# A change to a kernel

A Trainium2 kernel in raw Bass. Each change is traced through the code before it is run; then its result is given, and at the end why.

## The inputs

From the reference program:

~~~python
kernel_name = 'mk_flamingo_gated_d1_seqx_r8_8afc83'
~~~

The reference program's inputs, by name, type and shape:

~~~text
x: float32 [32, 56, 128]
ctx_1024: float32 [32, 1500, 128]
g_xattn: float32 [1]
g_ffn: float32 [1]
L0_xattn_Wq: float32 [128, 128]
L0_xattn_bq: float32 [128]
L0_xattn_Wk: float32 [128, 128]
L0_xattn_bk: float32 [128]
L0_xattn_Wv: float32 [128, 128]
L0_xattn_bv: float32 [128]
L0_xattn_Wo: float32 [128, 128]
L0_xattn_bo: float32 [128]
L0_ffn_router_w: float32 [160, 128]
L0_ffn_expert_bias: float32 [160]
L0_ffn_w_gate: float32 [160, 64, 128]
L0_ffn_w_down: float32 [160, 128, 64]
L0_ffn_w_gate_shared: float32 [64, 128]
L0_ffn_w_down_shared: float32 [128, 64]
~~~

## The kernel

This version passes the check below. Parts that the changes do not touch are left out, as marked.

~~~python
import concourse.bass as bass
from concourse import mybir
from contextlib import ExitStack
def flamingo_gated_block(nc, x, ctx, g_xattn, g_ffn, Wq, bq, Wk, bk, Wv, bv, Wo, bo,
                         router_w, expert_bias, w_gate, w_down, w_gate_shared, w_down_shared, out):
    fp32 = mybir.dt.float32
    fp16 = mybir.dt.float16
    ALU = mybir.AluOpType
    ACT = mybir.ActivationFunctionType
    AX = mybir.AxisListType
    B, T, D = x.shape
    C = ctx.shape[1]
    H = 16
    d = D // H
    E, I, _ = w_gate.shape
# ... lines 16 to 20 left out
    N = B * T
    PT = 2 * T
    NP = B // 2
    HT = H * T
    KT = 12
    KP = C // KT
    NCH = 3
    CK = C // NCH
    TPC = KT // NCH
    MT = HT // 128
    HG = 4
    GC = HT // HG
# ... lines 33 to 36 left out
    NTC = 4
    TC = N // NTC
    PPC = NP // NTC
    EP = E // 2
# ... lines 41 to 51 left out
    LOGITS_AT = {(B + 1, 1): (0, 1), (B + 1, 2): (2, 3)}
    PROB_AT, TOP_AT, COMB_AT = (B + 1, 3), (B + 1, 4), (B + 1, 8)
    COMBT_AT = {(B + 1, 11): 0, (B + 2, 0): 1, (B + 2, 1): 2}
    stk = ExitStack()
    with stk:
        def sb(name, shape, dt=fp32):
            return stk.enter_context(nc.sbuf_tensor(name, shape, dt))
        def sem(name):
            return stk.enter_context(nc.semaphore(name))
# ... lines 61 to 67 stand in the diff
        wqT = sb("wqT", [D, D])
        woT = sb("woT", [D, D])
        wk_hi = sb("wk_hi", [D, D], fp16)
        wk_lo = sb("wk_lo", [D, D], fp16)
        wv_hi = sb("wv_hi", [D, D], fp16)
        wv_lo = sb("wv_lo", [D, D], fp16)
        wo_m = sb("wo_m", [128, 4, D])
# ... lines 75 to 87 left out
        q_hi = sb("q_hi", [D, N], fp16)
        q_lo = sb("q_lo", [D, N], fp16)
        q_stk = sb("q_stk", [128, HG, N], fp16)
        ctx_in = sb("ctx_in", [KP, 2, KT, D])
        ctT = sb("ctT", [D, 2, 2, C], fp16)
        kparts = sb("kparts", [D, 2, 2, C], fp16)
# ... lines 94 to 100 stand in the diff
        p_exp = sb("p_exp", [128, PR, HT])
        o_raw = sb("o_raw", [128, OC])
        rec = sb("rec", [PT, 2, 4])
        rec_wide = sb("rec_wide", [PT, 2, 128])
        o_nrm = sb("o_nrm", [128, 4, 2, T])
        w_in = sb("w_in", [128, WPP, 2, 128])
        w_out = sb("w_out", [128, WPP, 4, 128], fp16)
        w_ring = sb("w_ring", [128, WR, 4, 128], fp16)
# ... lines 109 to 141 left out
        bank = [stk.enter_context(nc.psum_tensor(f"bank{i}", [128, 512], fp32)) for i in range(8)]
        ST = [bank[0], bank[1]]
        SM = [bank[2], bank[3]]
        OB = bank[4]
        PJ = [bank[5], bank[6]]
        EB = bank[7]
        SH = bank[4]
        YB = [bank[0], bank[1], bank[2], bank[3]]
        ZB = [bank[4], bank[5], bank[6], bank[7]]
        TOKB = [PJ[1], PJ[1], PJ[1], bank[2]]
        LGB = [bank[2], bank[3], bank[5], bank[6], bank[3], bank[0]]
        CTB = [bank[2], bank[3], bank[5], bank[6], bank[2], bank[3], bank[1], bank[2]]
        names = """consts weights_in bias_in small_in late_in x_in x_rest wp_tr wp_cp wp_lo
            ln_sub ln_sq ln_var ln_root table_loaded ln_done xn_tr xn_cp bqs_made gates_made bv_made
            q_mm q_hi_done q_lo_done q_rows wo_rows cv_mm constant_made pre_done sh_tr sh_cp sh_lo o_cleared
            t_done ct_hi ct_lo kp_done k_hi_done k_lo_done vp_done v_copied qblk_made qst_made
            sm_done sm_maxed neg_made neg_tr neg_copied st_done exp_done pv_done o_copied den_done rec_done wide_done spread_done
            nrm_done op_done x2_done w_tr w_hi_done w_lo_done
            xf_cp xh_cp xl_cp lg_mm lg_biased prob_done top_done comb_done cb_tr cb_cp c_stored
            z_done s_done h_done hh_done hl_done dn_done y_cp y_tr fin_done stored dve_chain""".split()
        S = {name: sem(name) for name in names}
        (consts, weights_in, bias_in, small_in, late_in, x_in, x_rest, wp_tr, wp_cp, wp_lo,
         ln_sub, ln_sq, ln_var, ln_root, table_loaded, ln_done, xn_tr, xn_cp, bqs_made, gates_made, bv_made,
         q_mm, q_hi_done, q_lo_done, q_rows, wo_rows, cv_mm, constant_made, pre_done, sh_tr, sh_cp, sh_lo, o_cleared,
         t_done, ct_hi, ct_lo, kp_done, k_hi_done, k_lo_done, vp_done, v_copied, qblk_made, qst_made,
         sm_done, sm_maxed, neg_made, neg_tr, neg_copied, st_done, exp_done, pv_done, o_copied, den_done, rec_done, wide_done, spread_done,
         nrm_done, op_done, x2_done, w_tr, w_hi_done, w_lo_done,
         xf_cp, xh_cp, xl_cp, lg_mm, lg_biased, prob_done, top_done, comb_done, cb_tr, cb_cp, c_stored,
         z_done, s_done, h_done, hh_done, hl_done, dn_done, y_cp, y_tr, fin_done, stored, dve_chain) = \
            [S[name] for name in names]
        ctx_here = [sem(f"ctx_here{i}") for i in range(2)]
        kst_here = [sem(f"kst_here{i}") for i in range(2)]
        row_here = [sem(f"row_here{i}") for i in range(2)]
        w_here = [sem(f"w_here{i}") for i in range(WPP)]
# ... lines 176 to 184 stand in the diff
        def num(hu):
            return hu[0] * 2 + hu[1]
        def on(step, n):
            return not isinstance(step[0], int) or 0 <= num(step) - n < B
        def until(eng, s, value):
            if not isinstance(value, int) or value > 0:
                eng.wait_ge(s, value)
        def attention(eng, body, loop_to=B, before={}):
            for s in range(4):
                if s in before:
                    before[s]()
                body((s // 2, s % 2))
            with eng.Fori(2, loop_to // 2) as h:
                body((h, 0))
                body((h, 1))
            for s in range(loop_to, B + 3):
                body((s // 2, s % 2))
        def aside(step, k, *stages):
            for at, stage in stages:
                if isinstance(step[0], int) and (num(step), k) == at:
# ... lines 205 to 211 stand in the diff
        def pj(step, kind, c):
            return PJ[(step[1] + 3 * c + "TKV".index(kind)) % 2]
        def row(ap):
            return ap.rearrange("(a n) -> a n", a=1)
# ... lines 216 to 219 left out
        def _(sp):
            def load_x(p0, p1, here):
                for b in range(2):
                    sp.dma_start(xt[b * T:(b + 1) * T, p0:p1, :],
                                 x.rearrange("(n b) t c -> b t n c", b=2)[b, :, p0:p1, :]).then_inc(here, 16)
# ... lines 225 to 229 left out
            sp.dma_start(ctx_in[:, 0, :, :], ctx[0].rearrange("(p j) c -> p j c", j=KT)).then_inc(ctx_here[0], 16)
            load_x(*REST, x_rest)
            sp.dma_start(bo_b[:, :], row(bo).to_broadcast([PT, D])).then_inc(small_in, 16)
            sp.dma_start(eb_b[:, :], row(expert_bias).to_broadcast([PT, E])).then_inc(small_in, 16)
            for n, g in enumerate((g_xattn, g_ffn)):
                sp.dma_start(g_raw[:, n:n + 1], row(g).to_broadcast([PT, 1])).then_inc(small_in, 16)
            sp.dma_start(ctx_in[:, 1, :, :], ctx[1].rearrange("(p j) c -> p j c", j=KT)).then_inc(ctx_here[1], 16)
# ... lines 237 to 259 stand in the diff
                    read, made = (b - 1) * (2 * KT), b * NCH + NCH
                    if not isinstance(h, int):
                        read, made = sp.to_reg(read), sp.to_reg(made)
# ... lines 263 to 285 stand in the diff
                sp.dma_start(w_ring[:, n, :, :], w_scratch[n]).then_inc(ring_here[n], 16)
            def weights_of(n, q, t0=0, t1=N):
                for a in range(2):
                    src = c_scratch[n:n + 1, a, t0:t1] if isinstance(n, int) else \
                        c_scratch[bass.ds(n, 1)].rearrange("o a t -> o (a t)")[:, a * N:(a + 1) * N]
                    sp.dma_start(c_ring[q][a * I:(a + 1) * I, t0:t1], src.to_broadcast([I, t1 - t0]))\
                      .then_inc(c_here[q], 16)
            for c0, c1 in ((0, NTC - 1), (NTC - 1, NTC)):
# ... lines 294 to 297 left out
                sp.wait_ge(pv_done, B * KT)
                sp.wait_ge(c_stored, 16 * c1)
# ... lines 300 to 310 left out
            for c in range(NTC):
                sp.wait_ge(fin_done, c + 1)
                for b in range(2):
                    sp.dma_start(out.rearrange("(n b) t c -> b t n c", b=2)[b, :, c * PPC:(c + 1) * PPC, :],
                                 xc[b * T:(b + 1) * T, c * PPC:(c + 1) * PPC, :]).then_inc(stored, 16)
            sp.wait_ge(stored, 16 * 2 * NTC)
        @block.gpsimd
        def _(pool):
            made = [0]
            def const(ins):
                made[0] += 1
                ins.then_inc(consts, 1)
                pool.wait_ge(consts, made[0])
# ... lines 324 to 327 left out
            def load_pair(step):
                for _, i in PREP_AT[step[1]]:
# ... lines 330 to 333 left out
                    pool.dma_start(w_in[:, i, 1, :].rearrange("p (e c) -> p e c", e=2),
                                   down_pairs[bass.ds(h * WPP + i, 1)].rearrange("a h e c -> h (a e) c"))\
                        .then_inc(w_here[i], 16)
            load_pair((0, 0))
            const(pool.memset(head_mask[:, :], 1.0))
            const(pool.affine_select(out=head_mask[:, :], in_=head_mask[:, :], compare_op=ALU.is_ge, fill=0.0,
                                     base=0, pattern=[[-d, H]], channel_multiplier=1))
# ... lines 341 to 348 stand in the diff
            assert made[0] == MASKS
            def store_pair(step):
                for _, i in PREP_AT[step[1]]:
                    h = step[0]
                    pool.wait_ge(w_hi_done, h * WPP + (i + 1))
                    pool.wait_ge(w_lo_done, h * WPP + (i + 1))
                    pool.dma_start(w_scratch[bass.ds(h * WPP + i, 1)].rearrange("a p b c -> p (a b) c"), w_out[:, i, :, :])\
                        .then_inc(w_stored[i], 16)
# ... lines 357 to 365 stand in the diff
                pool.wait_ge(ln_sub, 2)
                pool.tensor_tensor(xt[:, :, :], xt[:, :, :], bo_b[:, :].unsqueeze(1).to_broadcast([PT, NP, D]),
                                   ALU.add).then_inc(pre_done, 1)
            pool.wait_ge(q_hi_done, 1)
            def body(step):
                if on(step, 0):
                    h, u = step
                    b = num(step)
                    until(pool, sm_done, (b - 1) * (MT * NCH))
                    pool.tensor_tensor(q_blk[:, u, :, :],
                                       q_hi[:, bass.ds(b * T, T)].unsqueeze(1).to_broadcast([D, H, T]),
                                       head_mask[:, :].unsqueeze(2).to_broadcast([D, H, T]), ALU.mult)\
                        .then_inc(qblk_made, 1)
                if on(step, 1):
                    store_pair(back(step, 1))
                if on(step, -1):
                    load_pair(back(step, -1))
                if on(step, 1):
# ... lines 384 to 395 stand in the diff
                act.wait_ge(ln_sub, n)
                act.activation(sq, xc[:, p0:p1, :], ACT.Square).then_inc(ln_sq, 1)
            def load_root_table(n, sq, some):
                act.activation(sq[:, 0, 0:1], some, ACT.Sqrt).then_inc(table_loaded, 1)
                act.wait_ge(table_loaded, 1 if n == 1 else 2)
            def root(n, p0, p1):
                act.wait_ge(ln_var, n)
                act.activation(stat[:, 3, p0:p1], stat[:, 2, p0:p1], ACT.Sqrt).then_inc(ln_root, 1)
            def query_tokens(c0, c1):
                for c in range(c0, c1):
                    act.wait_ge(xn_tr, c + 1)
                    act.activation(xnT[:, c * TC:(c + 1) * TC], bank[c][:, 0:TC], ACT.Copy).then_inc(xn_cp, 1)
            def queries(c0, c1):
                for c in range(c0, c1):
                    act.wait_ge(q_mm, c + 1)
                    act.activation(q_hi[:, c * TC:(c + 1) * TC], bank[c][:, 0:TC],
                                   ACT.Identity, bias=bqs[:, 0:1], scale=QSCALE).then_inc(q_hi_done, 1)
            act.wait_ge(o_cleared, 2)
            load_root_table(1, sq_first, ones_d[0:PT, 0:1])
            square(1, sq_first, *FIRST)
            for n, w in enumerate((wqT, wk_hi, wv_hi, woT)):
                act.wait_ge(wp_tr, n + 1)
                act.activation(w[:, :], bank[n][:, 0:D], ACT.Copy).then_inc(wp_cp, 1)
# ... lines 419 to 424 left out
            def gates_and_shared():
                act.wait_ge(small_in, 16 * NSMALL)
                act.activation(tg[:, :], g_raw[:, :], ACT.Tanh).then_inc(gates_made, 1)
                act.wait_ge(cv_mm, 1)
                act.wait_ge(sh_tr, 3)
                act.activation(sg[:, 0, :], SH[:, 0:I], ACT.Copy).then_inc(sh_cp, 1)
                act.activation(sd[:, 0, :], SH[0:I, I:I + D], ACT.Copy).then_inc(sh_cp, 1)
                act.activation(rT[:, :], SH[:, I + D:I + D + E], ACT.Copy).then_inc(sh_cp, 1)
                act.wait_ge(consts, V_ONES)
            def body(step):
                for k in range(KT):
                    j, bt, there = tile_at(step, k, 0)
                    for f in range(2):
                        if there:
                            b = num(bt)
                            act.wait_ge(st_done, b * (2 * KT) + (2 * j + f + 1))
# ... lines 441 to 458 left out
            def tokens(c):
                act.wait_ge(xn_tr, NTC + c + 1)
                if c == 0:
                    act.wait_ge(qblk_made, B)
                act.activation(q_hi[:, c * TC:(c + 1) * TC], TOKB[c][:, 0:TC], ACT.Copy).then_inc(xh_cp, 1)
            def sigmoid(n, p0, p1):
                act.wait_ge(lg_biased, (p1 + 2) // 3)
                act.activation(prob[:, p0:p1, :], prob[:, p0:p1, :], ACT.Sigmoid).then_inc(prob_done, 1)
            def weights_out(c):
                if c == 0:
                    act.wait_ge(qst_made, B)
# ... lines 470 to 473 left out
            def values(bt, bank_v, c):
                u = bt[1]
                b = num(bt)
                act.wait_ge(vp_done, b * NCH + (c + 1))
# ... lines 478 to 485 left out
            def expert_weights(step, k):
                h, u = step
                for at, i in PREP_AT[u]:
                    if at == k and on(step, 0):
                        act.wait_ge(w_tr, h * WPP + (i + 1))
                        if not isinstance(h, int) or h > 0:
                            act.wait_ge(w_stored[i], h * 16)
                        act.activation(w_out[:, i, 0:4:2, :], EB[:, 0:256].rearrange("p (a b) -> p a b", a=2),
                                       ACT.Copy).then_inc(w_hi_done, 1)
            def evacuate(step, k):
                if k < 0 and on(step, 2):
                    b = num(back(step, 2))
# ... lines 498 to 504 stand in the diff
                    act.wait_ge(rec_done, b + 1)
                    act.activation(rec_wide[:, :, :].rearrange("p a (s r) -> p a s r", r=32),
                                   rec[:, :, :].unsqueeze(3).to_broadcast([PT, 2, 4, 32]), ACT.Copy)\
                       .then_inc(wide_done, 1)
                if k >= 0 and on(step, 0):
                    h, u = step
                    b = num(step)
                    c = k // TPC
                    if k % TPC == 0:
                        act.wait_ge(t_done, b * NCH + (c + 1))
                        act.activation(ctT[:, u, 0, c * CK:(c + 1) * CK], pj(step, "T", c)[:, 0:CK],
                                       ACT.Copy).then_inc(ct_hi, 1)
                    if k % TPC == 2:
                        act.wait_ge(kp_done, b * NCH + (c + 1))
# ... lines 519 to 525 stand in the diff
            load_root_table(4, sq_late, stat[:, 2, 0:1])
            square(4, sq_late, *LATE)
            root(4, *LATE)
            tokens(NTC - 1)
            sigmoid(2, *LATE)
            for t in range(NTC):
                act.wait_ge(z_done, t + 1)
                act.activation(h_f[0:I, t, :], ZB[t][0:I, 0:TC], ACT.Silu).then_inc(s_done, 1)
# ... lines 534 to 536 left out
            def silu(n, t, first=False):
# ... lines 538 to 541 left out
                act.activation(s_act[:, t % 2, :], ZB[t][:, 0:TC], ACT.Silu).then_inc(s_done, 1)
# ... lines 543 to 560 left out
            for c in range(NTC):
                act.wait_ge(dn_done, EP * NTC + (c + 1))
                act.activation(xnT[:, c * TC:(c + 1) * TC], YB[c][:, 0:TC], ACT.Copy).then_inc(y_cp, 1)
        @block.vector
        def _(dve):
# ... lines 566 to 571 left out
            v.memset(wo_m[:, :, :], 0.0).then_inc(o_cleared, 1)
            v.memset(ones_d[:, :], 1.0).then_inc(o_cleared, 1)
            def centre(p0, p1):
                link(v.reduce_sum(stat[:, 0, p0:p1], xt[:, p0:p1, :], axis=AX.X))
                link(v.tensor_scalar(stat[:, 1, p0:p1], stat[:, 0, p0:p1], -1.0 / D, None, ALU.mult))
                v.tensor_tensor(xc[:, p0:p1, :], xt[:, p0:p1, :],
                                stat[:, 1, p0:p1].unsqueeze(2).to_broadcast([PT, p1 - p0, D]),
                                ALU.add).then_inc(ln_sub, 1)
# ... lines 580 to 584 left out
            def scale(n, p0, p1):
                dve.wait_ge(ln_root, n)
                link(v.reciprocal(stat[:, 4, p0:p1], stat[:, 3, p0:p1]))
                v.tensor_tensor(xc[:, p0:p1, :], xc[:, p0:p1, :],
                                stat[:, 4, p0:p1].unsqueeze(2).to_broadcast([PT, p1 - p0, D]),
                                ALU.mult).then_inc(ln_done, 1)
            def queries(c0, c1):
                for c in range(c0, c1):
                    dve.wait_ge(q_hi_done, c + 1)
                    if c:
                        dve.wait_ge(q_lo_done, c)
                    link(v.tensor_scalar(q_tmp, bank[c][:, 0:TC], QSCALE, bqs[:, 0:1], ALU.mult, ALU.add))
                    v.tensor_tensor(q_lo[:, c * TC:(c + 1) * TC], q_tmp, q_hi[:, c * TC:(c + 1) * TC],
                                    ALU.subtract).then_inc(q_lo_done, 1)
# ... lines 599 to 601 left out
            for n, (lo, hi) in enumerate(((wk_lo, wk_hi), (wv_lo, wv_hi))):
                dve.wait_ge(wp_cp, n + 2)
# ... lines 604 to 608 left out
            dve.wait_ge(o_cleared, 2)
            v.tensor_scalar(bv_rep[:, :], ones_d[:, :], bvc[:, 0:1], None, ALU.mult).then_inc(bv_made, 1)
# ... lines 611 to 613 left out
            def constant_term():
                dve.wait_ge(small_in, 16 * NSMALL)
                dve.wait_ge(cv_mm, 1)
                dve.wait_ge(sh_cp, 3)
                link(v.tensor_tensor(bo_b[:, :], SH[0:PT, I + D + E:I + 2 * D + E], bo_b[:, :], ALU.add))
                dve.wait_ge(gates_made, 1)
                v.tensor_scalar(bo_b[:, :], bo_b[:, :], tg[:, 0:1], None, ALU.mult).then_inc(constant_made, 1)
                v.tensor_tensor(sg[:, 1, :], SH[:, 0:I], sg[:, 0, :], ALU.subtract).then_inc(sh_lo, 1)
                v.tensor_tensor(sd[:, 1, :], SH[0:I, I:I + D], sd[:, 0, :], ALU.subtract).then_inc(sh_lo, 1)
            def maxima(step, i):
                b = num(back(step, 1))
# ... lines 625 to 631 stand in the diff
                    for i in chunks_at(k, 0) if on(step, 1) else []:
                        maxima(step, i)
                    evacuate(step, k - 1)
                    if on(step, 3) and k == LAG:
                        b = num(back(step, 3))
                        dve.wait_ge(pv_done, b * KT + KT)
# ... lines 638 to 642 left out
                    if on(step, 1) and k == NEG_AT - 1:
                        b = num(back(step, 1))
                        dve.wait_ge(sm_maxed, b * (MT * NCH) + MT * NCH)
# ... lines 646 to 648 left out
                    aside(step, k, (CENTRE_REST_AT, centre_rest), (VAR_REST_AT, lambda: variance(2, sq_rest, *REST)),
                          (SCALE_REST_AT, lambda: scale(2, *REST)), (Q_REST_AT, lambda: queries(1, NTC)),
                          (CONSTANT_AT, constant_term),
                          (CENTRE_AT, lambda: centre(*EARLY)), (VAR_AT, lambda: variance(3, sq_early, *EARLY)),
                          (SCALE_AT, lambda: scale(3, *EARLY)),
                          *((at, lambda c=c: tokens(c)) for at, c in TOKENS_AT.items()),
                          *((at, lambda g=g: biased(g)) for at, g in LOGITS_AT.items()),
                          (TOP_AT, lambda: largest(1, *EARLY)), (COMB_AT, lambda: router_weights(*EARLY)))
            def tokens(c):
                if c == 0:
                    dve.wait_ge(q_rows, QROWS)
                dve.wait_ge(xh_cp, c + 1)
                cols = slice(c * TC, (c + 1) * TC)
                v.tensor_copy(xnT[:, cols], TOKB[c][:, 0:TC]).then_inc(xf_cp, 1)
                v.tensor_tensor(q_lo[:, cols], TOKB[c][:, 0:TC], q_hi[:, cols], ALU.subtract).then_inc(xl_cp, 1)
            def biased(groups):
                for q in groups:
# ... lines 666 to 672 stand in the diff
                                    eb_b[:, :].unsqueeze(1).to_broadcast([PT, n, E]), ALU.add).then_inc(lg_biased, 1)
            def largest(g, p0, p1):
                dve.wait_ge(prob_done, g)
                for n in range(p0, p1):
                    v.max(top[:, n, :], prob[:, n, :]).then_inc(top_done, 1)
                for n in range(p0, p1):
                    dve.wait_ge(top_done, 2 * p0 + (n - p0 + 1))
                    v.match_replace(comb[:, n, :], top[:, n, :], prob[:, n, :], 0.0).then_inc(top_done, 1)
            def router_weights(p0, p1):
# ... lines 682 to 685 left out
                dve.wait_ge(top_done, 2 * p1)
# ... lines 687 to 697 left out
            def evacuate(step, k):
                c = k // TPC
                if on(step, 3) and k == OUT_AT and back(step, 3)[1] == 1:
                    h = back(step, 3)[0]
                    dve.wait_ge(op_done, h + 1)
                    if isinstance(h, int) and h == 0:
                        dve.wait_ge(pre_done, 1)
                    v.scalar_tensor_tensor(out=xt[:, bass.ds(h, 1), :], in0=EB[0:PT, 0:D].unsqueeze(1),
                                           scalar=tg[:, 0:1], in1=xt[:, bass.ds(h, 1), :],
                                           op0=ALU.mult, op1=ALU.add).then_inc(x2_done, 1)
                if k >= 0 and on(step, 0):
                    h, u = step
                    b = num(step)
                    if k % TPC == 0:
                        dve.wait_ge(ct_hi, b * NCH + (c + 1))
                        v.tensor_tensor(ctT[:, u, 1, c * CK:(c + 1) * CK], pj(step, "T", c)[:, 0:CK],
                                        ctT[:, u, 0, c * CK:(c + 1) * CK], ALU.subtract).then_inc(ct_lo, 1)
                    if k % TPC == 2:
                        dve.wait_ge(k_hi_done, b * NCH + (c + 1))
                        v.scalar_tensor_tensor(out=kparts[:, u, 1, c * CK:(c + 1) * CK],
                                               in0=pj(step, "K", c)[:, 0:CK], scalar=bkc[:, 0:1],
                                               in1=kparts[:, u, 0, c * CK:(c + 1) * CK],
                                               op0=ALU.add, op1=ALU.subtract).then_inc(k_lo_done, 1)
# ... lines 721 to 725 left out
                if on(step, 3) and k == SPREAD_AT:
# ... lines 727 to 731 left out
                    v.tensor_tensor(o_nrm[:, :, u, :], EB[:, 0:OC].rearrange("p (n t) -> p n t", t=T),
                                    o_raw[:, :].rearrange("p (n t) -> p n t", t=T), ALU.mult).then_inc(nrm_done, 1)
# ... lines 734 to 778 left out
            for c in range(NTC):
                dve.wait_ge(y_tr, c + 1)
                v.scalar_tensor_tensor(out=xc[:, c * PPC:(c + 1) * PPC, :],
                                       in0=bank[4 + c][0:PT, :].rearrange("p (n c) -> p n c", c=D),
                                       scalar=tg[:, 1:2], in1=xt[:, c * PPC:(c + 1) * PPC, :],
                                       op0=ALU.mult, op1=ALU.add).then_inc(fin_done, 1)
        @block.tensor
        def _(pe):
            pe.wait_ge(consts, IDENT)
# ... lines 788 to 790 left out
            def transpose_tokens(c, bank_c):
                for i in range(PPC):
                    last = pe.transpose(bank_c[:, i * PT:(i + 1) * PT], xc[:, c * PPC + i, :], ident[0:PT, 0:PT])
                last.then_inc(xn_tr, 1)
            pe.wait_ge(wp_cp, 4)
# ... lines 796 to 800 left out
            def queries(c0, c1):
                for c in range(c0, c1):
                    pe.wait_ge(xn_cp, c + 1)
                    pe.matmul(bank[c][:, 0:TC], wqT[:, :], xnT[:, c * TC:(c + 1) * TC], start=True, stop=True)\
                      .then_inc(q_mm, 1)
            query_tokens(1, 0, 1)
            queries(0, 1)
            def shared_and_router():
                pe.wait_ge(late_in, 16 * 3)
                pe.transpose(SH[:, 0:I], sh_raw[0:I, 0, :], ident[0:I, 0:I]).then_inc(sh_tr, 1)
                pe.transpose(SH[0:I, I:I + D], sh_raw[:, 1, 0:I], ident[:, :]).then_inc(sh_tr, 1)
                for a in range(2):
                    last = pe.transpose(SH[:, I + D + a * (E // 2):I + D + (a + 1) * (E // 2)], r_raw[:, a, :],
                                        ident[0:E // 2, 0:E // 2])
                last.then_inc(sh_tr, 1)
                pe.wait_ge(bv_made, 1)
                pe.matmul(SH[0:PT, I + D + E:I + 2 * D + E], bv_rep[:, :], woT[:, :], start=True, stop=True)\
                  .then_inc(cv_mm, 1)
                pe.wait_ge(q_hi_done, NTC)
                pe.wait_ge(q_lo_done, NTC)
                pe.wait_ge(consts, MASKS)
            def bank_free():
                pe.wait_ge(consts, K_ONES)
                pe.wait_ge(sh_cp, 3)
                pe.wait_ge(sh_lo, 2)
                pe.wait_ge(constant_made, 1)
                pe.wait_ge(wo_rows, 16 * H)
            def value_product(bt, j):
                h, u = bt
                b = num(bt)
                pe.wait_ge(exp_done, b * (2 * KT) + (2 * j + 2))
                if j % TPC == 0:
                    pe.wait_ge(v_copied, b * NCH + (j // TPC + 1))
                if j == 0:
                    until(pe, o_copied, b)
                for g in range(VG):
                    at, w = (0, VC) if g < 4 else (VC, T)
                    src = VC * g if g < 4 else 4 * VC + T * (g - 4)
                    last = pe.matmul(OB[32 * (g % 4):32 * (g % 4) + 32, at:at + w],
                                     v_sb[0:KP, u, j, g, :], p_exp[0:KP, j % PR, src:src + w],
                                     start=(j == 0 and g < 4), stop=(j == KT - 1), skip_group_check=True)
                last.then_inc(pv_done, 1)
            def scores(bt, j, f):
# ... lines 844 to 880 stand in the diff
                        h, u = step
                        b = num(step)
                        if k % TPC == 0:
                            if c == 0:
                                pe.wait_ge(ctx_here[u], h * 16 + 16)
                            until(pe, k_hi_done, b * NCH + c)
                            until(pe, k_lo_done, b * NCH + c)
                            for i in range(TPC):
                                last = pe.transpose(pj(step, "T", c)[:, i * KP:(i + 1) * KP],
                                                    ctx_in[:, u, c * TPC + i, :], ident[0:KP, 0:KP])
                            last.then_inc(t_done, 1)
                        if k % TPC == 2:
                            pe.wait_ge(ct_lo, b * NCH + (c + 1))
                            until(pe, v_copied, (b - 1) * NCH + c)
                            for i, (w, part) in enumerate(((wk_hi, 0), (wk_lo, 0), (wk_hi, 1))):
                                last = pe.matmul(pj(step, "K", c)[:, 0:CK], w[:, :],
                                                 ctT[:, u, part, c * CK:(c + 1) * CK], start=(i == 0), stop=(i == 2))
                            last.then_inc(kp_done, 1)
                    if on(step, 1) and k % TPC == 3:
                        u = back(step, 1)[1]
                        b = num(back(step, 1))
                        if on(step, 0):
                            pe.wait_ge(ct_lo, (b + 1) * NCH + (c + 1))
                        else:
                            pe.wait_ge(k_lo_done, (b + 1) * NCH)
                            pe.wait_ge(v_copied, b * NCH + c)
                        for i in range(TPC):
                            cols = slice((c * TPC + i) * KP, (c * TPC + i + 1) * KP)
                            for n, (part, w) in enumerate(((0, wv_hi), (0, wv_lo), (1, wv_hi))):
                                last = pe.matmul(pj(step, "V", c)[0:KP, i * D:(i + 1) * D], ctT[:, u, part, cols],
                                                 w[:, :], start=(n == 0), stop=(n == 2))
                        last.then_inc(vp_done, 1)
                    if on(step, 0):
                        h, u = step
                        for n, (at, i) in enumerate(PREP_AT[u]):
                            if at == k:
# ... lines 917 to 920 left out
                                if at > SPREAD_AT and on(step, 3):
                                    pe.wait_ge(nrm_done, num(back(step, 3)) + 1)
                                for a in range(2):
                                    last = pe.transpose(EB[:, a * 128:(a + 1) * 128], w_in[:, i, a, :], ident[:, :])
                                last.then_inc(w_tr, 1)
                    if on(step, 3) and k == DEN_AT:
# ... lines 927 to 930 left out
                        else:
                            pe.wait_ge(neg_copied, min(num(back(step, 1)), B))
# ... lines 933 to 935 left out
                        for a in range(2):
                            last = pe.matmul(EB[0:PT, 4 * a:4 * a + 4], o_raw[:, a * PT:(a + 1) * PT], den_pick[:, :],
                                             start=True, stop=True)
                        last.then_inc(den_done, 1)
                    if on(step, 3) and k == SPREAD_AT:
                        pe.wait_ge(wide_done, num(back(step, 3)) + 1)
                        for a in range(2):
                            last = pe.matmul(EB[:, a * PT:(a + 1) * PT], rec_wide[:, a, :], ident[0:PT, 0:PT],
                                             start=True, stop=True)
                        last.then_inc(spread_done, 1)
                    if on(step, 3) and k == OUT_AT and back(step, 3)[1] == 1:
# ... lines 947 to 950 left out
                        for n in range(4):
                            last = pe.matmul(EB[0:PT, 0:D], o_nrm[:, n, :, :].rearrange("p a t -> p (a t)"),
                                             wo_m[:, n, :], start=(n == 0), stop=(n == 3))
                        last.then_inc(op_done, 1)
                    if on(step, 1) and k == NEG_AT:
# ... lines 956 to 958 left out
                        if on(step, 3):
                            pe.wait_ge(nrm_done, num(back(step, 3)) + 1)
# ... lines 961 to 981 left out
            def logits(groups):
                for q in groups:
# ... lines 984 to 993 left out
                    for i in range(n):
                        last = pe.matmul(LGB[q][0:PT, i * E:(i + 1) * E],
                                         xnT[:, (3 * q + i) * PT:(3 * q + i + 1) * PT], rT[:, :], start=True, stop=True)
                    last.then_inc(lg_mm, 1)
            def weights_out(c):
# ... lines 999 to 1005 left out
                for a in range(2):
                    for i in range(PPC):
                        last = pe.transpose(CTB[2 * c + a][0:EP, i * PT:(i + 1) * PT],
# ... lines 1009 to 1015 left out
            def shared_up(t):
                for i, (a, b) in enumerate(hilo):
                    last = pe.matmul(ZB[t][0:I, 0:TC], sg[:, a, :], xparts[b][:, t * TC:(t + 1) * TC],
                                     start=(i == 0), stop=(i == 2))
                last.then_inc(z_done, 1)
            def up(m, t, q):
                pe.wait_ge(s_done, m - (NTC - 1))
                for j, (a, b) in enumerate(hilo):
                    last = pe.matmul(ZB[t][:, 0:TC], w_ring[:, q, a, :], xparts[b][:, t * TC:(t + 1) * TC],
# ... lines 1025 to 1042 left out
            def down(n, t, q, shared=False, end=False):
                pe.wait_ge(hl_done, n * NTC + (NTC + t + 1))
                for i, (a, b) in enumerate(hilo):
                    rows = slice(0, I if shared else 128)
                    w = sd[:, a, :] if shared else w_ring[:, q, 2 + a, :]
                    last = pe.matmul(YB[t][:, 0:TC], w, hparts[b][rows, t, :], start=(shared and i == 0),
# ... lines 1049 to 1064 left out
            def finish(c):
                pe.wait_ge(y_cp, c + 1)
                for i in range(PPC):
                    last = pe.transpose(bank[4 + c][0:PT, i * D:(i + 1) * D],
# ... lines 1069 to 1097 left out
~~~

## The check

Each version is built for the chip and then run in the instruction-level simulator with its race detector on. The run must end, and the outputs must be finite and agree with the reference within bounds. A version can fail by a data race, a semaphore race, a deadlock, NaN or inf, wrong values, a read of memory that it has not written, or a refusal by the build. The simulator fills memory that was never written with NaN and refuses most reads of bytes that still belong to an earlier tile.

## Change 1, to the kernel above

~~~diff
--- before.py
+++ after.py
@@ -61,7 +61,9 @@
         ident = sb("ident", [128, 128])
         ident16 = sb("ident16", [128, 128], fp16)
         head_mask = sb("head_mask", [128, H], fp16)
-        stack_mask = sb("stack_mask", [96, HG], fp16)
+        stack_mask = sb("stack_mask", [128, 2], fp16)
+        quad_mask = sb("quad_mask", [128, 4], fp16)
+        oct_mask = sb("oct_mask", [128, 8], fp16)
         den_pick = sb("den_pick", [128, 4])
         ones_d = sb("ones_d", [D, PT])
         w_raw = sb("w_raw", [128, 4, D])
@@ -94,7 +96,7 @@
         k_stk = sb("k_stk", [128, 2, HG, C], fp16)
         v_sb = sb("v_sb", [128, 2, KT, VG, 32])
         q_blk = sb("q_blk", [D, 2, H, T], fp16)
-        q_st = sb("q_st", [128, 2, HG, HG, T], fp16)
+        q_st = sb("q_st", [128, 2, HG, 2, T], fp16)
         part_max = sb("part_max", [128, MT, NCH])
         neg_max = sb("neg_max", [128, MT], fp16)
         neg_row = sb("neg_row", [MT, 128], fp16)
@@ -176,9 +178,17 @@
         w_stored = [sem(f"w_stored{i}") for i in range(WPP)]
         c_here = [sem(f"c_here{i}") for i in range(WR)]
         ring_here = [sem(f"ring_here{i}") for i in range(WR)]
-        IDENT, MASKS, V_ONES, K_ONES = 2, 11, 12, 13
+        IDENT, MASKS, V_ONES, K_ONES = 2, 12, 13, 14
         NSMALL = 4
-        QROWS = 2 * 16 * 3 * HG
+        HR = 16
+        KROWS = 16 * 2 * 3 * HG
+        QFIRST, QROWS = KROWS, 2 * KROWS
+        UPPER, LOWER = (64, 128), (0, 64)
+        MAXIMA = []
+        for c in range(NCH):
+            MAXIMA += [(m, c) for n in range(NCH) for m in (NCH + 1 + n, n)]
+            if c < NCH - 1:
+                MAXIMA += [(NCH, c)] if c == 0 else [(NCH, c), (NCH, c + 1)]
         def back(hu, n):
             v = hu[1] - n
             return (hu[0] + v // 2, v % 2)
@@ -205,7 +215,11 @@
                     stage()
         def chunks_at(k, place):
             i = 2 * k + place
-            return [i] if i < MT * NCH else []
+            if k < NCH:
+                return [i]
+            if k == NCH:
+                return [i] if place == 0 else []
+            return [i - 1] if i - 1 < MT * NCH else []
         def tile_at(step, k, late):
             j = k - LAG - late
             return (j, back(step, 2), on(step, 2)) if j >= 0 else (j + KT, back(step, 3), on(step, 3))
@@ -237,23 +251,34 @@
             sp.dma_start(sh_raw[0:I, 0, :], w_gate_shared).then_inc(late_in, 16)
             sp.dma_start(sh_raw[:, 1, 0:I], w_down_shared).then_inc(late_in, 16)
             sp.dma_start(r_raw[:, :, :], router_w.rearrange("(a p) h -> p a h", a=2)).then_inc(late_in, 16)
-            def stack_queries(c0, c1):
+            def stack_queries(c0, c1, parts):
                 sp.wait_ge(q_hi_done, c1)
                 sp.wait_ge(q_lo_done, c1)
                 cols = slice(c0 * TC, c1 * TC)
-                for g in range(HG):
-                    for r, part in enumerate((q_hi, q_lo, q_hi)):
-                        sp.dma_start(q_stk[32 * r:32 * r + 32, g, cols], part[32 * g:32 * g + 32, cols])\
-                          .then_inc(q_rows, 16)
-            stack_queries(0, 1)
-            sp.wait_ge(wp_cp, 4)
-            sp.wait_ge(o_cleared, 1)
-            for h in range(H):
-                g, c = (h // 3, h % 3) if h < 12 else (h - 12, 3)
-                p0 = 32 * g + (d * c if c < 3 else 0)
-                sp.dma_start(wo_m[p0:p0 + d, c, :], woT[d * h:d * h + d, :]).then_inc(wo_rows, 16)
-            stack_queries(1, NTC)
+                for r in parts:
+                    for f in range(2):
+                        for g in range(HG):
+                            p0 = 64 * f + HR * r
+                            sp.dma_start(q_stk[p0:p0 + HR, g, cols],
+                                         (q_hi, q_lo, q_hi)[r][64 * f + HR * g:64 * f + HR * g + HR, cols])\
+                              .then_inc(q_rows, 16)
+            stack_queries(0, 1, (0, 1, 2))
+            def output_rows():
+                sp.wait_ge(wp_cp, 4)
+                sp.wait_ge(o_cleared, 1)
+                for h in range(H):
+                    g, c = (h // 3, h % 3) if h < 12 else (h - 12, 3)
+                    p0 = 32 * g + (d * c if c < 3 else 0)
+                    sp.dma_start(wo_m[p0:p0 + d, c, :], woT[d * h:d * h + d, :]).then_inc(wo_rows, 16)
+            def load_ctx(step):
+                if on(step, -1) and not (isinstance(step[0], int) and num(step) < 1):
+                    h, u = back(step, -1)
+                    b = num((h, u))
+                    sp.wait_ge(t_done, (b - 1) * NCH)
+                    sp.dma_start(ctx_in[:, u, :, :], ctx[bass.ds(b, 1)].rearrange("a (p j) c -> p (a j) c", j=KT))\
+                      .then_inc(ctx_here[u], 16)
             def body(step):
+                load_ctx(step)
                 if on(step, 1):
                     h, u = back(step, 1)
                     b = num((h, u))
@@ -263,23 +288,25 @@
                     until(sp, st_done, read)
                     sp.wait_ge(k_lo_done, made)
                     for g in range(HG):
-                        for r, part in enumerate((0, 0, 1)):
-                            sp.dma_start(k_stk[32 * r:32 * r + 32, u, g, :], kparts[32 * g:32 * g + 32, u, part, :])\
-                              .then_inc(kst_here[u], 16)
-                if on(step, -1) and not (isinstance(step[0], int) and num(step) < 1):
-                    h, u = back(step, -1)
-                    b = num((h, u))
-                    sp.wait_ge(t_done, (b - 1) * NCH)
-                    sp.dma_start(ctx_in[:, u, :, :], ctx[bass.ds(b, 1)].rearrange("a (p j) c -> p (a j) c", j=KT))\
-                      .then_inc(ctx_here[u], 16)
+                        for f in range(2):
+                            for r, part in enumerate((0, 0, 1)):
+                                p0 = 64 * f + HR * r
+                                sp.dma_start(k_stk[p0:p0 + HR, u, g, :],
+                                             kparts[64 * f + HR * g:64 * f + HR * g + HR, u, part, :])\
+                                  .then_inc(kst_here[u], 16)
+                if isinstance(step[0], int) and 1 <= num(step) < 4:
+                    stack_queries(1, NTC, (num(step) - 1,))
                 if on(step, 1):
                     u = back(step, 1)[1]
                     b = num(back(step, 1))
                     sp.wait_ge(qst_made, b + 1)
                     sp.wait_ge(neg_copied, b + 1)
-                    sp.dma_start(q_st[96:97, u, :, :, :].rearrange("p a b c -> p (a b c)"), neg_row[:, :])\
-                      .then_inc(row_here[u], 16)
-            attention(sp, body, B - 2)
+                    for p0, c0, tiles, cols in ((3 * HR, 0, (0, 3), (0, 128)), (3 * HR, 384, (3, 4), (0, 64)),
+                                                (64 + 3 * HR, 0, (3, 4), (64, 128)), (64 + 3 * HR, 64, (4, 7), (0, 128))):
+                        n = (tiles[1] - tiles[0]) * (cols[1] - cols[0])
+                        sp.dma_start(q_st[p0:p0 + 1, u, :, :, :].rearrange("p a b c -> p (a b c)")[:, c0:c0 + n],
+                                     neg_row[slice(*tiles), slice(*cols)]).then_inc(row_here[u], 16)
+            attention(sp, body, B - 2, {1: output_rows})
             for i in range(WPP):
                 sp.wait_ge(w_stored[i], 16 * (B // 2))
             for n in range(WR):
@@ -341,8 +368,10 @@
             const(pool.affine_select(out=head_mask[:, :], in_=head_mask[:, :], compare_op=ALU.is_ge, fill=0.0,
                                      base=d - 1, pattern=[[d, H]], channel_multiplier=-1))
             const(pool.tensor_copy(ident16[:, :], ident[:, :]))
-            for r in range(3):
-                const(pool.tensor_copy(stack_mask[32 * r:32 * r + 32, :], head_mask[32 * r:32 * r + 32, 4 * r:4 * r + 4]))
+            for f in range(2):
+                const(pool.tensor_copy(oct_mask[64 * f:64 * f + 64, :], head_mask[64 * f:64 * f + 64, 8 * f:8 * f + 8]))
+            const(pool.tensor_tensor(quad_mask[:, :], oct_mask[:, 0:4], oct_mask[:, 4:8], ALU.add))
+            const(pool.tensor_tensor(stack_mask[:, :], quad_mask[:, 0:2], quad_mask[:, 2:4], ALU.add))
             const(pool.memset(den_pick[:, :], 0.0))
             const(pool.affine_select(out=den_pick[:, :], in_=den_pick[:, :], compare_op=ALU.not_equal, fill=1.0,
                                      base=3 * d, pattern=[[32, 4]], channel_multiplier=-1))
@@ -357,9 +386,11 @@
             def ones():
                 const(pool.memset(v_sb[:, :, :, :, :], 1.0))
                 assert made[0] == V_ONES
-                const(pool.memset(k_stk[96:97, :, :, :], 1.0))
+                const(pool.memset(k_stk[:, :, :, :], 1.0))
                 assert made[0] == K_ONES
                 pool.wait_ge(q_hi_done, NTC)
+                pool.wait_ge(q_rows, QFIRST)
+            def all_rows():
                 pool.wait_ge(q_rows, QROWS)
             def add_constant():
                 pool.wait_ge(constant_made, 1)
@@ -384,12 +415,12 @@
                     h, u = back(step, 1)
                     b = num((h, u))
                     until(pool, st_done, (b - 1) * (2 * KT))
-                    for g in range(HG):
-                        last = pool.tensor_tensor(q_st[0:96, u, g, :, :],
-                                                  q_stk[0:96, g, bass.ds(b * T, T)].unsqueeze(1).to_broadcast([96, HG, T]),
-                                                  stack_mask[:, :].unsqueeze(2).to_broadcast([96, HG, T]), ALU.mult)
-                    last.then_inc(qst_made, 1)
-            attention(pool, body, B - 2, {1: ones, 2: add_constant})
+                    rows = 64 + 3 * HR
+                    pool.tensor_tensor(q_st[0:rows, u, :, :, :],
+                                       q_stk[0:rows, :, bass.ds(b * T, T)].unsqueeze(2).to_broadcast([rows, HG, 2, T]),
+                                       stack_mask[0:rows, :].unsqueeze(1).unsqueeze(3)
+                                       .to_broadcast([rows, HG, 2, T]), ALU.mult).then_inc(qst_made, 1)
+            attention(pool, body, B - 2, {1: ones, 2: add_constant, 3: all_rows})
         @block.scalar
         def _(act):
             def square(n, sq, p0, p1):
@@ -498,7 +529,7 @@
                     act.wait_ge(neg_tr, b + 1)
                     if not (isinstance(b, int) and b == 0):
                         hp, up = back(step, 3)
-                        act.wait_ge(row_here[up], hp * 16 + 16)
+                        act.wait_ge(row_here[up], hp * 64 + 64)
                     act.activation(neg_row[:, :], EB[0:MT, 0:64].bitcast(fp16), ACT.Copy).then_inc(neg_copied, 1)
                 if on(step, 3) and k - 1 == DEN_AT:
                     b = num(back(step, 3))
@@ -519,7 +550,7 @@
                         if c == 0:
                             until(act, sm_done, (b - 1) * (MT * NCH))
                             if not isinstance(h, int) or h > 0:
-                                act.wait_ge(kst_here[u], h * (16 * 3 * HG))
+                                act.wait_ge(kst_here[u], h * KROWS)
                         act.activation(kparts[:, u, 0, c * CK:(c + 1) * CK], pj(step, "K", c)[:, 0:CK],
                                        ACT.Identity, bias=bkc[:, 0:1]).then_inc(k_hi_done, 1)
             attention(act, body, B, {1: gates_and_shared})
@@ -625,7 +656,8 @@
                 if i == 0:
                     until(dve, neg_made, b)
                 dve.wait_ge(sm_done, b * (MT * NCH) + (i + 1))
-                v.reduce_max(part_max[:, i // NCH, i % NCH:i % NCH + 1], SM[(back(step, 1)[1] + i) % 2][:, 0:CK],
+                m, c = MAXIMA[i]
+                v.reduce_max(part_max[:, m, c:c + 1], SM[(back(step, 1)[1] + i) % 2][:, 0:CK],
                              axis=AX.X).then_inc(sm_maxed, 1)
             def body(step):
                 for k in range(KT):
@@ -666,7 +698,7 @@
                     n = min(3, NP - 3 * q)
                     if q == 0:
                         for u in range(2):
-                            dve.wait_ge(kst_here[u], (B // 2) * (16 * 3 * HG))
+                            dve.wait_ge(kst_here[u], (B // 2) * KROWS)
                     dve.wait_ge(lg_mm, q + 1)
                     v.tensor_tensor(prob[:, 3 * q:3 * q + n, :],
                                     LGB[q][0:PT, 0:n * E].rearrange("p (n e) -> p n e", e=E),
@@ -844,37 +876,40 @@
                 h, u = bt
                 b = num(bt)
                 if j == 0 and f == 0:
-                    pe.wait_ge(kst_here[u], h * (16 * 3 * HG) + 16 * 3 * HG)
-                    pe.wait_ge(row_here[u], h * 16 + 16)
+                    pe.wait_ge(kst_here[u], h * KROWS + KROWS)
+                    pe.wait_ge(row_here[u], h * 64 + 64)
                 until(pe, exp_done, b * (2 * KT) + (2 * j + f - 1))
-                for g in (2 * f, 2 * f + 1):
-                    last = pe.matmul(ST[f][0:KP, (g % 2) * GC:(g % 2 + 1) * GC],
-                                     k_stk[0:97, u, g, j * KP:(j + 1) * KP],
-                                     q_st[0:97, u, g, :, :].rearrange("p a t -> p (a t)"), start=True, stop=True)
+                rows = slice(64 * f, 64 * f + 3 * HR + 1)
+                for g in range(HG):
+                    last = pe.matmul(ST[f][0:KP, g * 2 * T:(g + 1) * 2 * T],
+                                     k_stk[rows, u, g, j * KP:(j + 1) * KP],
+                                     q_st[rows, u, g, :, :].rearrange("p a t -> p (a t)"), start=True, stop=True)
                 last.then_inc(st_done, 1)
             def maxima(step, i):
                 u = back(step, 1)[1]
                 b = num(back(step, 1))
-                m, c = i // NCH, i % NCH
+                m, c = MAXIMA[i]
                 if i == 0:
                     pe.wait_ge(qblk_made, b + 1)
                     pe.wait_ge(k_hi_done, b * NCH + NCH)
                 until(pe, sm_maxed, b * (MT * NCH) + (i - 1))
-                rows = q_blk[:, u, :, :].rearrange("p a t -> p (a t)")[:, 128 * m:128 * m + 128]
-                pe.matmul(SM[(u + i) % 2][:, 0:CK], rows, kparts[:, u, 0, c * CK:(c + 1) * CK],
+                p0, p1 = LOWER if m < NCH else UPPER if m > NCH else (0, 128)
+                rows = q_blk[p0:p1, u, :, :].rearrange("p a t -> p (a t)")[:, 128 * m:128 * m + 128]
+                pe.matmul(SM[(u + i) % 2][:, 0:CK], rows, kparts[p0:p1, u, 0, c * CK:(c + 1) * CK],
                           start=True, stop=True).then_inc(sm_done, 1)
             def body(step):
                 for k in range(KT):
                     js, bs, scores_there = tile_at(step, k, 0)
                     jv, bv_, values_there = tile_at(step, k, 1)
+                    halves = k % TPC < NCH and on(step, 1)
                     for f in range(2):
+                        for i in chunks_at(k, f) if halves else []:
+                            maxima(step, i)
                         if scores_there:
                             scores(bs, js, f)
-                        for i in chunks_at(k, 0) if f == 0 and on(step, 1) else []:
-                            maxima(step, i)
                     if values_there:
                         value_product(bv_, jv)
-                    for i in chunks_at(k, 1) if on(step, 1) else []:
+                    for i in chunks_at(k, 0) + chunks_at(k, 1) if on(step, 1) and not halves else []:
                         maxima(step, i)
                     c = k // TPC
                     if on(step, 0):
~~~

### Trace

1. Hunks in order.
 - `stack_mask` becomes [128,2]; `quad_mask` and `oct_mask` are new.
 - `q_st` becomes [128,2,HG,2,T].
 - Constants MASKS/V_ONES/K_ONES become 12/13/14. HR, KROWS, QFIRST, UPPER/LOWER and the MAXIMA order are added, and QROWS gets a new value.
 - `chunks_at` is renumbered.
 - SP: `stack_queries` writes 16-row pieces by part, `output_rows` moves before step 1, `load_ctx` moves to the front of the body, `k_stk` receives 24 DMAs, and `q_st` receives four row pieces.
 - Pool: new mask building, `k_stk` memset on all partitions, `all_rows` before step 3, and one `q_st` instruction on 112 rows.
 - ACT: `row_here` scales to 64 and `kst_here` to KROWS.
 - DVE: MAXIMA indices and KROWS.
 - PE: scores with 49 rows per half, maxima on 64-row halves, and a new issue order.

2. Shapes. The four `neg_row` pieces run over tiles 0..6, so MT=7, HT=896 and T=56. Piece 1 has 3*128=384 columns at 0, and piece 2 has 64 at 384, giving 448 for row 48. Piece 3 has 64 at 0, and piece 4 has 384 at 64, giving 448 for row 112. `q_st` per u holds HG*2*T=448. These fit.

3. MAXIMA. c=0 gives (4,0),(0,0),(5,0),(1,0),(6,0),(2,0),(3,0), which is 7. c=1 gives six plus (3,1),(3,2), reaching 15. c=2 gives six, so 21 distinct pairs. `chunks_at`: k=0..2 gives 0..5, k=3 gives 6 only, k=4 gives 7,8, k=10 gives 19,20, and k=11 gives nothing. The count is 21.

4. Do different row tiles of PE share a bank at the same time? i=5 (lower) and i=7 (upper) both use `SM[(u+i)%2]`. Chunk 7 waits `sm_maxed` >= 21b+6, so chunk 5 has been read, and hence finished. At a batch change, i=0 of b waits 21b-1, which covers chunk 19 of the old batch; its bank is (1-u+19)%2=u, the same one. The scores keep half 0 in bank 0 and half 1 in bank 1, each behind `exp_done`. The Trainium skill's PSUM page warns of row tiles colliding in one bank; the `sm_maxed` wait closes this.

5. Are half contractions complete? Heads 0..7 fill columns 0..447 and rows 0..63. Tiles 0..2 end at 383, so LOWER suffices. Tiles 4..6 begin at 512, so UPPER suffices. Tile 3 uses all rows.

6. Masks. `oct_mask` holds p//8-8f, `quad_mask` folds it modulo 4, and `stack_mask` modulo 2. Column a of group g is head 8f+2g+a, and its score columns start at (2g+a)*56, the head order that `value_product` indexes. The const count grows by one (three copies become 2+1+1), 11 to 12, as MASKS says.

7. Query row counts. `stack_queries(0, 1, ...)` issues 3*2*4=24 DMAs, 384 increments, equal to QFIRST. The three later calls issue 8 each, 384 more, so QROWS=768. Pool's step 1 uses b=0. Its step 2 uses b=1, whose columns 56..111 lie in chunk 0 provided TC>=112; PT=112 and TC is a multiple of it (`PPC`). `all_rows` covers b=2 in step 3. SP issues the part for step 3 after its step-3 `k_stk` copies and before its step-3 wait on `qst_made`, so Pool is not held in a cycle there.

8. `k_stk`, first batch. Pool's `ones` runs before step 1 and issues `const(pool.memset(k_stk[:, :, :, :], 1.0))`. The old version wrote only row 96, which no key copy touched. The new one covers rows 0..47 and 64..111, the destination of `sp.dma_start(k_stk[p0:p0 + HR, u, g, :], ...)`. What orders these two writes? SP at step 1 (b=0) has `until(sp, st_done, read)` with read negative, so no wait, then `sp.wait_ge(k_lo_done, made)` with made=3. Before that come `output_rows` with `wp_cp` and `o_cleared`, `load_ctx` with `t_done` >= 3, and the early `q_hi_done`, `q_lo_done`.

9. Can `k_lo_done`=3 carry Pool's memset indirectly? Its third increment comes from DVE in step 0 at k=10, after `k_hi_done` (ACT, step 0), `kp_done` (PE, step 0) and `ct_lo`. The other engines' waits on consts are IDENT at PE's start, MASKS in `shared_and_router`, V_ONES in ACT's `gates_and_shared`, and K_ONES in PE's `bank_free`. V_ONES is only 13, before this memset, and is waited on after ACT's step 0. `bank_free` needs `sh_cp` >= 3, which ACT gives only after its step 0, which needs PE's step 0; so `bank_free` comes after the product behind `k_lo_done`=3. In the other direction, Pool's memset waits for none of SP's `k_stk` copies. The SP lines of this body are all printed. The memset and the DMA for u=0 are unordered. K_ONES protects PE's read in step 2 but not the DMA's write. If the memset landed late it would also replace keys by ones.

10. For u=1 the DMA at step 2 waits `k_lo_done`=6. But u=0 is already open.

11. `q_stk`, the Pool read. `rows = 64 + 3 * HR` = 112, so `q_stk[0:rows, ...]` includes rows 48..63. The DMAs write p0=0,16,32 and 64,80,96 with 16 rows each: 0..47 and 64..111. Who writes 48..63? No printed line does. The const counter leaves Pool no hidden memset: ident 2, `head_mask` 3, `ident16` 1, masks 4, `den_pick` 2, total 12. DVE has some unprinted lines, but the old kernel had no need of one. So Pool multiplies never-written bytes, which are NaN. The product rows 49..63 of `q_st` are not read by the scores (0..48 and 64..112), and row 48 is overwritten by SP after `qst_made`. It is still a read of unwritten memory.

12. Row 48 overwrite: SP waits `qst_made` >= b+1 before its DMA, and the next Pool write waits `st_done`, so that pair is ordered. Row 112 is outside Pool's range. `row_here` gets 4*16=64 per use, and both waits say 64.

13. Ranking. Pool's queue does the `k_stk` memset, then waits for `q_hi_done` NTC and QFIRST, then does step 1's `q_blk`, `store_pair` and `load_pair`, and only then reads `q_stk`. SP can issue the `k_stk` DMAs as soon as `k_lo_done` is 3. The unordered write pair is probably met before the unwritten read, though the margin depends on timing. The forecast is a data race on `k_stk` between Pool's full memset and SP's first key copies, with the unwritten rows 48..63 of `q_stk` as the second fault.

Verdict before the run: it fails with a data race (chance of passing: 4 in 100).

### Result

The version failed with a data race.

~~~text
RaceCondition: Single-core race (core 0)
WRITE(k_stk) without proper synchronization with prior op WRITE(k_stk) which is Pool instruction #30, but this WRITE is only synchronized with Pool instructions through #7. The current op is SDMA packets on HWDGE queue of SP (qSPDynamicHW) engines 0,1,2,3,4,5,6,7,8,9,10,11,12,13,14,15 (#61 on engine 0).
Prior Instruction I-648 :  PL Memset wait:S[consts]>=13 out=[dt.float16@k_stk_set:[[12000, 128], [1, 12000]]] mode=Const constant=15360  update:S[consts]++1
Current Instruction I-119 :  SP DMACopy wait:S[k_lo_done]>=3 out=[dt.float16@k_stk_set:[[12000, 16], [1, 1500]]] in=[dt.float16@kparts_set:[[6000, 16], [1, 1500]]] queue=qSPDynamicHW mode=Copy oob_is_err=True cce_op=AluOpType.bypass single_packet=False ant_dge_precooked=False  update:S[kst_here0]+=16
~~~

## Trying a fix

Steps 8 and 9 found it: Pool memset I-648 brings `consts` from 13 to `K_ONES`=14, while SP copy I-119 waits only `k_lo_done`>=3. SP needs `K_ONES`. Also mended: step 11's unwritten rows, and `QFIRST`, which later `q_rows` increments can help reach.

~~~diff
--- before.py
+++ after.py
@@ -265,4 +265,6 @@
             stack_queries(0, 1, (0, 1, 2))
             def output_rows():
+                sp.wait_ge(q_rows, QFIRST)
+                sp.wait_ge(consts, K_ONES)
                 sp.wait_ge(wp_cp, 4)
                 sp.wait_ge(o_cleared, 1)
@@ -416,9 +418,12 @@
                     b = num((h, u))
                     until(pool, st_done, (b - 1) * (2 * KT))
-                    rows = 64 + 3 * HR
-                    pool.tensor_tensor(q_st[0:rows, u, :, :, :],
-                                       q_stk[0:rows, :, bass.ds(b * T, T)].unsqueeze(2).to_broadcast([rows, HG, 2, T]),
-                                       stack_mask[0:rows, :].unsqueeze(1).unsqueeze(3)
-                                       .to_broadcast([rows, HG, 2, T]), ALU.mult).then_inc(qst_made, 1)
+                    rows = 3 * HR
+                    for p0 in (0, 64):
+                        last = pool.tensor_tensor(q_st[p0:p0 + rows, u, :, :, :],
+                                                  q_stk[p0:p0 + rows, :, bass.ds(b * T, T)].unsqueeze(2)
+                                                  .to_broadcast([rows, HG, 2, T]),
+                                                  stack_mask[p0:p0 + rows, :].unsqueeze(1).unsqueeze(3)
+                                                  .to_broadcast([rows, HG, 2, T]), ALU.mult)
+                    last.then_inc(qst_made, 1)
             attention(pool, body, B - 2, {1: ones, 2: add_constant, 3: all_rows})
         @block.scalar
~~~

SP reaches its first `k_stk` copy only after both memsets. Pool's `ones` memsets need nothing that SP issues later, so no cycle forms. The first 384 `q_rows` increments now precede the later ones. Two 48-row multiplies read only rows that the DMAs write, and rows 48 and 112 stay with SP. `qst_made` still rises once per batch. A further hidden fault in the new PE order or in left-out lines is the remaining risk. Chance of passing: 82 in 100.

The patched version failed with a data race.

~~~text
RaceCondition: Serialization hazard (Pool instruction with Q7 core 4 reading SBUF partitions 64-79 then Pool instruction with Q7 core 0 reading SBUF partitions 64-79): the earlier instruction is Pool instruction #31 and engine Pool is only synchronized with Pool instructions through #30 when the current instruction issues; two Q7 cores both reading, or both writing, the same 16 SBUF partitions at the same time can corrupt data and hang the Pool engine (seen on trn2 hardware). Make the Pool engine wait for the earlier instruction's completion before it issues the current one.
Earlier instruction:
I-654 :  PL TensorTensor wait:S[q_rows]>=384 out=[dt.float16@q_blk_set+896:[[1792, 128], [1, 896]]] in=[dt.float16@q_hi_set+56:[[1792, 128], [0, 16], [1, 56]], dt.float16@head_mask_set:[[16, 128], [1, 16], [0, 56]]] op=AluOpType.mult  update:S[qblk_made]++1
Current instruction:
[cut]
~~~

### A second try, on top of the first

The `k_stk` race is gone; the split made by the first patch brought this fault. Pool counts its cores from an operand's start partition. I-654, Pool instruction #31 with increment `qblk_made`, starts at partition 0, so core 4 reads partitions 64-79. The current instruction is cut from the message; by the code it is the multiply at `p0` = 64, whose core 0 reads those same partitions. Pool waits for neither `qblk_made` nor the first half in between. The repair must keep one partition start and still read no unwritten row. One 112-row multiply does so once rows 48 to 63 of `q_stk` are written. A memset from partition 0, counted in `consts` and awaited by SP before its first `q_stk` copy, supplies them. Waits around each half would mend the same hazard with more synchronization.

~~~diff
--- before.py
+++ after.py
@@ -179,5 +179,5 @@
         c_here = [sem(f"c_here{i}") for i in range(WR)]
         ring_here = [sem(f"ring_here{i}") for i in range(WR)]
-        IDENT, MASKS, V_ONES, K_ONES = 2, 12, 13, 14
+        IDENT, MASKS, V_ONES, K_ONES = 2, 13, 14, 15
         NSMALL = 4
         HR = 16
@@ -263,4 +263,5 @@
                                          (q_hi, q_lo, q_hi)[r][64 * f + HR * g:64 * f + HR * g + HR, cols])\
                               .then_inc(q_rows, 16)
+            sp.wait_ge(consts, MASKS)
             stack_queries(0, 1, (0, 1, 2))
             def output_rows():
@@ -378,4 +379,5 @@
             const(pool.affine_select(out=den_pick[:, :], in_=den_pick[:, :], compare_op=ALU.not_equal, fill=1.0,
                                      base=3 * d, pattern=[[32, 4]], channel_multiplier=-1))
+            const(pool.memset(q_stk[:, :, :], 0.0))
             assert made[0] == MASKS
             def store_pair(step):
@@ -418,12 +420,9 @@
                     b = num((h, u))
                     until(pool, st_done, (b - 1) * (2 * KT))
-                    rows = 3 * HR
-                    for p0 in (0, 64):
-                        last = pool.tensor_tensor(q_st[p0:p0 + rows, u, :, :, :],
-                                                  q_stk[p0:p0 + rows, :, bass.ds(b * T, T)].unsqueeze(2)
-                                                  .to_broadcast([rows, HG, 2, T]),
-                                                  stack_mask[p0:p0 + rows, :].unsqueeze(1).unsqueeze(3)
-                                                  .to_broadcast([rows, HG, 2, T]), ALU.mult)
-                    last.then_inc(qst_made, 1)
+                    rows = 64 + 3 * HR
+                    pool.tensor_tensor(q_st[0:rows, u, :, :, :],
+                                       q_stk[0:rows, :, bass.ds(b * T, T)].unsqueeze(2).to_broadcast([rows, HG, 2, T]),
+                                       stack_mask[0:rows, :].unsqueeze(1).unsqueeze(3)
+                                       .to_broadcast([rows, HG, 2, T]), ALU.mult).then_inc(qst_made, 1)
             attention(pool, body, B - 2, {1: ones, 2: add_constant, 3: all_rows})
         @block.scalar
~~~

Every operand of the multiply starts at partition 0 again, so each Q7 core keeps its own 16 partitions, and all 112 rows are written. The new memset makes the counts 13, 14 and 15. SP's wait for `MASKS` orders its copies behind it; Pool needs nothing from SP up to there, so no cycle forms. A literal `consts` count in a left-out line, or a later hidden race, remains possible. Chance of passing: 85 in 100.

The patched version passed the check.

The run confirms that the patched version meets none of the three faults: the `k_stk` race, the core hazard, unwritten rows; it was not run on a chip. "The repair must keep one partition start" is too strong, since waits around each half would also do. No run tested the `q_stk` memset or the `QFIRST` wait alone. The patch orders somewhat more than the race needs: SP's `wo_m` copies wait for `K_ONES` and `QFIRST`, though they need neither. Its first `q_stk` copies need their wait for `MASKS` because of the new `q_stk` memset.

## Why change 1 failed

The rule that decides the case is the message's: two writes of the same bytes, one by a compute engine and one by a DMA, need synchronization. The Trainium skill's architecture page also calls unsynced concurrent access a real hazard. In the passing kernel the memset touched only `k_stk[96:97, ...]`, while the copies wrote rows 0 to 95, so disjoint rows protected them.

On a chip a late memset would turn keys into ones. Whether it would be late is not run.

The first try showed a second rule: in a Pool compute instruction the Q7 cores are counted from the operand's start partition. Two instructions with different starts can put two cores on the same 16 partitions, and program order does not keep those cores apart.

The trace in hindsight. The forecast was right. Steps 8 and 9 decided it, and both hold. Step 9 leans on left-out call sites (`bank_free`), and step 11 on unprinted DVE lines. The result settles that no hidden path orders the pair.

Step 11's second fault was never reported by a run. The first try avoided it by splitting the multiply and met the core hazard instead; the patched version writes rows 48 to 63 with a memset and keeps one instruction.

Step 7 totalled 384 and 768 but did not ask whether later copies on `q_rows` could help to meet the wait for 384. SP's step 1 reaches them with no wait on `q_rows`, so by the code they could: their increments are ordered neither after Pool's wait nor after the increments it counts. The patched version makes SP wait for `QFIRST` first. No run showed this fault.

To carry over. When a one-time fill is widened from rows that no copy touches to the whole buffer, check that every DMA into that buffer is ordered after the fill, for example by a wait on the fill's own increment or through a chain of waits that includes it. A wait on the producer of the DMA's source does not by itself give that order.
